# A change to a kernel

A Trainium2 kernel in Tile. Each change is traced through the code before it is run; then its result is given, and at the end why.

## The inputs

From the reference program:

~~~python
kernel_name = 'mk_adaln_d2_jaxref_r4_6d61d8'
~~~

The reference program's inputs, by name, type and shape:

~~~text
L0_attn_query: float32 [4, 2048, 256]
L0_attn_Wq: float32 [256, 256]
L0_attn_bq: float32 [256]
L0_attn_Wk: float32 [256, 256]
L0_attn_bk: float32 [256]
L0_attn_Wv: float32 [256, 256]
L0_attn_bv: float32 [256]
L0_attn_Wo: float32 [256, 256]
L0_attn_bo: float32 [256]
L0_attn_proj: float32 [16, 64, 16]
L0_ffn_Wr: float32 [48, 256]
L0_ffn_W1: float32 [48, 4, 256, 256]
L0_ffn_b1: float32 [48, 4, 256]
L0_ffn_W2: float32 [48, 4, 256, 64]
L0_ffn_b2: float32 [48, 4, 64]
L0_c: float32 [4, 256]
L0_wmod: float32 [256, 1536]
L1_attn_A_log: float32 [16, 256]
L1_attn_B: float32 [16, 256]
L1_attn_C: float32 [256, 16]
L1_attn_D: float32 [256]
L1_ffn_W_r: float32 [256, 256]
L1_ffn_W_k: float32 [256, 256]
L1_ffn_W_v: float32 [256, 256]
L1_ffn_mu_r: float32 [256]
L1_ffn_mu_k: float32 [256]
L1_c: float32 [4, 256]
L1_wmod: float32 [256, 1536]
~~~

## The kernel

This version passes the check below.

~~~python
from contextlib import ExitStack
import concourse.bass as bass
import concourse.tile as tile
from concourse import mybir
from concourse.masks import make_identity
from concourse._compat import with_exitstack
F32 = mybir.dt.float32
I32 = mybir.dt.int32
BF16 = mybir.dt.bfloat16
AF = mybir.ActivationFunctionType
ALU = mybir.AluOpType
AX = mybir.AxisListType
PSUM = bass.MemoryType.PSUM
DRAM = bass.MemoryType.DRAM
P = 128
B, N, D = 4, 2048, 256
H, DH, J = 16, 16, 64
NE, CAP, NS, M, KO = 48, 256, 4, 256, 64
T = B * N
NB = 4
NT = 4
KC = D // P
NST = 16
NCH = N // P
CG = 32
EPS_LN = 1e-5
EPS_FEAT = 1e-4
EPS_DEN = 0.01
RATIO = J ** -0.5
C_SEL, C_SLOT, C_EROW, C_IOTA, C_PAIR, C_SHIFT, C_LAG, C_SIGN, C_BACK, C_CARRY, C_TURN, C_END = \
    0, 8, 10, 58, 186, 314, 442, 571, 700, 702, 766, 894
class Net:
    def __init__(self, ctx, tc, a, out):
        self.ctx, self.tc, self.nc, self.a, self.out = ctx, tc, tc.nc, a, out
    def setup(self):
        nc, tc, a = self.nc, self.tc, self.a
        cp = self.cp = self.ctx.enter_context(tc.tile_pool(name="const", bufs=1))
        self.dram = self.ctx.enter_context(tc.tile_pool(name="dram", bufs=1, space=DRAM))
        self.stat = self.ctx.enter_context(tc.tile_pool(name="stat", bufs=2))
        self.x = cp.tile([P, T // P, D], F32, name="x")
        self.xs = []
        xv = a["x"].rearrange("(g t p) c -> g p t c", p=P, t=NT)
        for g in range(B * NB):
            xt = self.x[:, g * NT:(g + 1) * NT, :]
            nc.sync.dma_start(out=xt, in_=xv[g])
            self.xs.append(xt)
        self.cst = cp.tile([P, C_END], F32, name="cst")
        nc.scalar.dma_start(out=self.cst, in_=a["cst"])
        self.ident = cp.tile([P, P], F32, name="ident")
        make_identity(nc, self.ident)
        self.ones = cp.tile([P, P], F32, name="ones")
        nc.vector.memset(self.ones, 1.0)
        self.lneps = cp.tile([P, 1], F32, name="lneps")
        nc.vector.memset(self.lneps, EPS_LN)
        self.modT, self.sc = [], []
        with tc.tile_pool(name="modw", bufs=1) as mw, tc.tile_pool(name="modp", bufs=2, space=PSUM) as mp:
            for l in range(2):
                cT = mw.tile([P, KC, B], F32, name=f"cT{l}")
                nc.scalar.dma_start(out=cT, in_=a[f"c{l}"])
                sg = mw.tile([P, KC, B], F32, name=f"sg{l}")
                nc.scalar.activation(sg, cT, AF.Sigmoid)
                sc = cp.tile([P, KC, B], F32, name=f"sc{l}")
                nc.vector.tensor_mul(sc, cT, sg)
                wm = mw.tile([P, KC, 6 * D], F32, name=f"wm{l}")
                nc.scalar.dma_start(out=wm, in_=a[f"wmod{l}"])
                ps = mp.tile([P, 12, B], F32, name="ps_mod")
                for j in range(12):
                    for kc in range(KC):
                        nc.tensor.matmul(ps[:, j, :], wm[:, kc, j * P:(j + 1) * P], sc[:, kc, :],
                                         start=kc == 0, stop=kc == KC - 1)
                mt = cp.tile([P, 12, B], F32, name=f"modT{l}")
                nc.vector.tensor_copy(mt, ps)
                for j in (2, 8):
                    nc.vector.tensor_scalar(mt[:, j:j + 2, :], ps[:, j:j + 2, :], 1.0, None, ALU.add)
                self.clip(mw, mt[:, 4:6, :], ps[:, 4:6, :], [P, 2, B])
                self.modT.append(mt)
                self.sc.append(sc)
    def clip(self, pool, out, g, shape):
        nc = self.nc
        sign = pool.tile(shape, F32, name="clip_s")
        nc.vector.tensor_scalar(sign, g, 0.0, 2.0, ALU.is_ge, ALU.mult)
        mag = pool.tile(shape, F32, name="clip_m")
        nc.vector.tensor_copy(mag, g)
        nc.vector.scalar_tensor_tensor(mag, mag, -1.0, mag, ALU.mult, ALU.max)
        nc.vector.tensor_scalar(mag, mag, 0.25, None, ALU.max)
        nc.vector.scalar_tensor_tensor(out, sign, 1.0, mag, ALU.subtract, ALU.mult)
    def rows(self, pool, psum, l, idx, kind, name):
        nc = self.nc
        bc = pool.tile([P, B, D], F32, name=name, bufs=1)
        with self.tc.tile_pool(name=f"rows_{name}", bufs=1) as tmp:
            w = tmp.tile([P, KC, D], F32, name="wrow")
            nc.scalar.dma_start(out=w, in_=self.a[f"wmod{l}"][:, :, idx * D:(idx + 1) * D])
            sc = tmp.tile([P, KC, B, P], F32, name="scrow")
            nc.vector.tensor_copy(sc, self.sc[l].unsqueeze(3).to_broadcast([P, KC, B, P]))
            for b in range(B):
                ps = psum.tile([P, 512], F32, name="mm")
                for kc in range(KC):
                    nc.tensor.matmul(ps[:, 0:D], sc[:, kc, b, :], w[:, kc, :],
                                     start=kc == 0, stop=kc == KC - 1)
                if kind == "plus1":
                    nc.vector.tensor_scalar(bc[:, b, :], ps[:, 0:D], 1.0, None, ALU.add)
                elif kind == "clip":
                    self.clip(tmp, bc[:, b, :], ps[:, 0:D], [P, D])
                else:
                    nc.vector.tensor_copy(bc[:, b, :], ps[:, 0:D])
        return bc
    def norm_stats(self, b):
        nc = self.nc
        mv = self.stat.tile([P, NB * NT, 2], F32, name="mv")
        for g in range(NB):
            for i in range(NT):
                st = self.stat.tile([P, 6], F32, name="bnst", bufs=4)
                nc.vector.bn_stats(st, self.xs[b * NB + g][:, i, :])
                nc.vector.bn_aggr(mv[:, g * NT + i, :], st)
        sd = self.stat.tile([P, NB * NT], F32, name="sd")
        nc.scalar.activation(sd, mv[:, :, 1], AF.Sqrt, bias=self.lneps)
        rs = self.stat.tile([P, NB * NT], F32, name="rs")
        nc.vector.reciprocal(rs, sd)
        return mv, rs
    def norm_T(self, pool, psum, b, l, first, dst):
        nc = self.nc
        mv, rs = self.norm_stats(b)
        mt = self.modT[l]
        for g in range(NB):
            hT = dst(g)
            xh = pool.tile([P, NT, D], F32, name="xh", bufs=2)
            for i in range(NT):
                t = g * NT + i
                nc.vector.tensor_scalar(xh[:, i, :], self.xs[b * NB + g][:, i, :], mv[:, t, 0:1], rs[:, t:t + 1],
                                        ALU.subtract, ALU.mult)
            for kc in range(KC):
                ps = psum.tile([P, 512], F32, name="mm")
                for i in range(NT):
                    nc.tensor.transpose(ps[:, i * P:(i + 1) * P], xh[:, i, kc * P:(kc + 1) * P], self.ident)
                nc.scalar.activation(hT[:, kc, :], ps, AF.Identity,
                                     bias=mt[:, first + kc, b:b + 1], scale=mt[:, first + 2 + kc, b:b + 1])
            yield g
    def attention(self):
        nc, tc, a, ident, ones = self.nc, self.tc, self.a, self.ident, self.ones
        sel = self.cst[:, C_SEL:C_SEL + 8]
        with ExitStack() as own:
            def pool(name, bufs, **k):
                return own.enter_context(tc.tile_pool(name=name, bufs=bufs, **k))
            aw = pool("aw", 1)
            pmm = pool("pmm", 2, space=PSUM)
            ga = self.rows(aw, pmm, 0, 2, "clip", "ga")
            ab, a2, a3 = pool("ab", 1), pool("a2", 2), pool("a3", 3)
            pbig, pacc = pool("pbig", 2, space=PSUM), pool("pacc", 1, space=PSUM)
            W = {}
            for n in ("Wq", "Wk", "Wv", "Wo"):
                W[n] = aw.tile([P, KC, D], F32, name=n)
                nc.scalar.dma_start(out=W[n], in_=a[n])
            bqk = aw.tile([P, 2, KC], F32, name="bqk")
            nc.scalar.dma_start(out=bqk[:, 0, :], in_=a["bq"])
            nc.scalar.dma_start(out=bqk[:, 1, :], in_=a["bk"])
            bvo = aw.tile([P, 2, D], F32, name="bvo")
            nc.scalar.dma_start(out=bvo[:, 0, :], in_=a["bv"].partition_broadcast(P))
            nc.scalar.dma_start(out=bvo[:, 1, :], in_=a["bo"].partition_broadcast(P))
            pj = aw.tile([P, KC, 512], F32, name="pj")
            nc.scalar.dma_start(out=pj, in_=a["proj"])
            nc.vector.tensor_scalar(pj, pj, float(DH) ** -0.25, None, ALU.mult)
            epsc = aw.tile([P, P], F32, name="epsc")
            nc.vector.memset(epsc, EPS_FEAT)
            def project(hT, w, which, dst):
                sq = a2.tile([P, KC, 512], F32, name="sq")
                for mo in range(KC):
                    ps = pmm.tile([P, 512], F32, name="mm")
                    for kc in range(KC):
                        nc.tensor.matmul(ps, W[w][:, kc, mo * P:(mo + 1) * P], hT[:, kc, :],
                                         start=kc == 0, stop=kc == KC - 1)
                    bias = bqk[:, which, mo:mo + 1]
                    nc.scalar.activation(sq[:, mo, :], ps, AF.Square, bias=bias)
                    nc.vector.tensor_scalar(dst[:, mo, :], ps, bias, None, ALU.add)
                return sq
            def norms(sq, dst):
                ps = pmm.tile([P, 512], F32, name="mm")
                for i in range(NT):
                    for kc in range(KC):
                        c0 = i * H + kc * 8
                        nc.tensor.matmul(ps[:, c0:c0 + 8], sq[:, kc, i * P:(i + 1) * P], sel, start=True, stop=True)
                nc.vector.tensor_copy(dst, ps[:, 0:NT * H].rearrange("p (t h) -> p t h", h=H))
            def features(xT, i, bias):
                ps = pbig.tile([P, H, J], F32, name="big")
                for kc in range(KC):
                    nc.tensor.matmul(ps[:, kc * 8:(kc + 1) * 8, :], xT[:, kc, i * P:(i + 1) * P], pj[:, kc, :],
                                     start=True, stop=True)
                if callable(bias):
                    bias = bias(ps)
                e = a3.tile([P, H, J], F32, name="e")
                nc.vector.tensor_tensor(e, ps, bias.unsqueeze(2).to_broadcast([P, H, J]), ALU.subtract)
                nc.scalar.activation(e, e, AF.Exp)
                return e
            for b in range(B):
                hTs = []
                def block(g):
                    hTs.append(a2.tile([P, KC, 512], F32, name="hT"))
                    return hTs[-1]
                steps = self.norm_T(a2, pmm, b, 0, 0, block)
                qT = ab.tile([P, KC, N], F32, name="qT")
                qd = a2.tile([P, NB * NT, H], F32, name="qd")
                kT = ab.tile([P, KC, N], F32, name="kT")
                kd = a2.tile([P, NB * NT, H], F32, name="kd")
                va = ab.tile([P, NB * NT, 8, 33], F32, name="va")
                nc.gpsimd.memset(va[:, :, :, 32:33], 1.0)
                mk = a2.tile([P, 8, NB], F32, name="mk")
                for blk in range(NB):
                    next(steps)
                    hT = hTs[blk]
                    kblk = kT[:, :, blk * 512:(blk + 1) * 512]
                    norms(project(hT, "Wk", 1, kblk), kd[:, blk * NT:(blk + 1) * NT, :])
                    norms(project(hT, "Wq", 0, qT[:, :, blk * 512:(blk + 1) * 512]), qd[:, blk * NT:(blk + 1) * NT, :])
                    for i in range(NT):
                        ps = pmm.tile([P, 512], F32, name="mm")
                        t = blk * NT + i
                        for kc in range(KC):
                            nc.tensor.matmul(ps[:, 0:D], hT[:, kc, i * P:(i + 1) * P], W["Wv"][:, kc, :],
                                             start=kc == 0, stop=kc == KC - 1)
                        nc.vector.tensor_tensor(va[:, t, :, 0:32], ps[:, 0:D].rearrange("p (c d) -> p c d", d=32),
                                                bvo[:, 0, :].rearrange("p (c d) -> p c d", d=32), ALU.add)
                    for c in range(0, 8, 2):
                        ps = pbig.tile([P, 2, 512], F32, name="big")
                        for u in range(2):
                            cc = (c + u) % 4
                            nc.tensor.matmul(ps[:, u, :], pj[:, c // 4, cc * P:(cc + 1) * P], kblk[:, c // 4, :],
                                             start=True, stop=True)
                        nc.vector.tensor_reduce(mk[:, c:c + 2, blk], ps, AX.X, ALU.max)
                mk8 = a2.tile([P, 8], F32, name="mk8")
                nc.vector.tensor_reduce(mk8, mk, AX.X, ALU.max)
                ps = pmm.tile([P, 512], F32, name="mm")
                nc.tensor.transpose(ps[0:8, 0:P], mk8, ident)
                st = a2.tile([8, 2], F32, name="st")
                nc.vector.tensor_reduce(st, ps[0:8, 0:P].rearrange("p (i j) -> p i j", j=J), AX.X, ALU.max)
                se = a2.tile([8, 8, 2], F32, name="se")
                nc.vector.tensor_tensor(se, ident[0:8, 0:8].unsqueeze(2).to_broadcast([8, 8, 2]),
                                        st.unsqueeze(1).to_broadcast([8, 8, 2]), ALU.mult)
                ps = pmm.tile([P, 512], F32, name="mm")
                nc.tensor.matmul(ps[:, 0:H], ones[0:8, :], se.rearrange("p c i -> p (c i)"), start=True, stop=True)
                kb = a2.tile([P, NB * NT, H], F32, name="kb")
                nc.vector.tensor_tensor(kb, kd, ps[:, 0:H].unsqueeze(1).to_broadcast([P, NB * NT, H]), ALU.add)
                kvp = pacc.tile([P, 8, 33], F32, name="kvp")
                vsp = pacc.tile([P, 8, 33], F32, name="vsp")
                last = NB * NT - 1
                for t in range(NB * NT):
                    e = features(kT, t, kb[:, t, :]).rearrange("p h j -> p (h j)")
                    for c in range(8):
                        nc.tensor.matmul(kvp[:, c, :], e[:, c * P:(c + 1) * P], va[:, t, c, :],
                                         start=t == 0 and c == 0, stop=t == last and c == 7, skip_group_check=True)
                    nc.tensor.matmul(vsp, epsc, va[:, t, :, :], start=t == 0, stop=t == last)
                vs = a2.tile([P, 8, 33], F32, name="vs")
                nc.scalar.copy(vs, vsp)
                kv = a2.tile([P, 8, 34], F32, name="kv")
                nc.gpsimd.memset(kv, 0.0)
                for i in range(2):
                    r = slice(i * 64, (i + 1) * 64)
                    nc.vector.scalar_tensor_tensor(kv[r, :, i * 16:(i + 1) * 16], kvp[r, :, i * 16:(i + 1) * 16], RATIO,
                                                   vs[r, :, i * 16:(i + 1) * 16], ALU.mult, ALU.add)
                    nc.vector.scalar_tensor_tensor(kv[r, :, 32 + i:33 + i], kvp[r, :, 32:33], RATIO,
                                                   vs[r, :, 32:33], ALU.mult, ALU.add)
                ps = pmm.tile([P, 512], F32, name="mm")
                nc.tensor.matmul(ps[:, 0:272], epsc, kv.rearrange("p c d -> p (c d)"), start=True, stop=True)
                cv = a2.tile([P, 8, 34], F32, name="cv")
                nc.scalar.copy(cv, ps[:, 0:272].rearrange("p (c d) -> p c d", d=34))
                for blk in range(NB):
                    xt = self.xs[b * NB + blk]
                    for i in range(NT):
                        t = blk * NT + i
                        def bias(ps):
                            qm = a2.tile([P, H], F32, name="qm")
                            nc.vector.tensor_reduce(qm, ps, AX.X, ALU.max)
                            qb = a2.tile([P, H], F32, name="qb")
                            nc.vector.tensor_add(qb, qm, qd[:, t, :])
                            return qb
                        e = features(qT, t, bias).rearrange("p h j -> p (h j)")
                        pt = pbig.tile([P, 8, P], F32, name="big")
                        for c in range(8):
                            nc.tensor.transpose(pt[:, c, :], e[:, c * P:(c + 1) * P], ident)
                        eT = a2.tile([P, 8, P], F32, name="eT")
                        nc.scalar.copy(eT, pt)
                        ps = pmm.tile([P, 512], F32, name="mm")
                        for c in range(8):
                            nc.tensor.matmul(ps[:, c * 34:(c + 1) * 34], eT[:, c, :], kv[:, c, :], start=True, stop=True)
                        nd = a2.tile([P, 8, 34], F32, name="nd")
                        nc.vector.scalar_tensor_tensor(nd, ps[:, 0:272].rearrange("p (c d) -> p c d", d=34), RATIO,
                                                       cv, ALU.mult, ALU.add)
                        rd = a2.tile([P, 8, 2], F32, name="rd")
                        nc.vector.tensor_scalar(rd, nd[:, :, 32:34], EPS_DEN, None, ALU.max)
                        nc.vector.reciprocal(rd, rd)
                        o = a2.tile([P, 8, 2, DH], F32, name="o")
                        nc.vector.tensor_tensor(o, nd[:, :, 0:32].rearrange("p c (i d) -> p c i d", d=DH),
                                                rd.unsqueeze(3).to_broadcast([P, 8, 2, DH]), ALU.mult)
                        of = o.rearrange("p c i d -> p (c i d)")
                        ps = pmm.tile([P, 512], F32, name="mm")
                        for kc in range(KC):
                            nc.tensor.transpose(ps[:, kc * P:(kc + 1) * P], of[:, kc * P:(kc + 1) * P], ident)
                        oT = a2.tile([P, D], F32, name="oT")
                        nc.scalar.copy(oT, ps[:, 0:D])
                        ps = pmm.tile([P, 512], F32, name="mm")
                        for kc in range(KC):
                            nc.tensor.matmul(ps[:, 0:D], oT[:, kc * P:(kc + 1) * P], W["Wo"][:, kc, :],
                                             start=kc == 0, stop=kc == KC - 1)
                        y = a2.tile([P, D], F32, name="y")
                        nc.vector.tensor_tensor(y, ps[:, 0:D], bvo[:, 1, :], ALU.add)
                        nc.gpsimd.tensor_mul(y, y, ga[:, b, :])
                        nc.gpsimd.tensor_add(xt[:, i, :], xt[:, i, :], y)
    def experts(self):
        nc, tc, a, ident, ones = self.nc, self.tc, self.a, self.ident, self.ones
        cst = self.cst
        slot = cst[:, C_SLOT:C_SLOT + 2]
        iota = cst[:, C_IOTA:C_IOTA + P]
        HN = T // 2
        NBK = T // P
        hd = self.dram.tile([T, D], F32, name="hd")
        acc = self.dram.tile([T, D], F32, name="acc")
        tab = self.dram.tile([NE * NBK, 2 * P], F32, name="tab")
        cend = self.dram.tile([NE, NBK], F32, name="cend")
        with tc.tile_pool(name="ew", bufs=2) as ew, tc.tile_pool(name="ep", bufs=1) as ep:
            blk = ep.tile([P, 2, NE], F32, name="blk")
            ridx = ep.tile([P, 2, NE], I32, name="ridx")
            def weights(e):
                w1 = ew.tile([P, NS, KC, M], F32, name="w1")
                nc.sync.dma_start(out=w1, in_=a["W1"][e])
                w2 = ew.tile([P, NS, KC, KO], F32, name="w2")
                nc.sync.dma_start(out=w2, in_=a["W2"][e])
                b2 = ew.tile([1, D], F32, name="b2")
                nc.sync.dma_start(out=b2, in_=a["b2"][e:e + 1, :])
                return w1, w2, b2
            with tc.tile_pool(name="tk", bufs=1) as tk, tc.tile_pool(name="t2", bufs=2) as t2, \
                    tc.tile_pool(name="tp", bufs=3, space=PSUM) as tp:
                lg = tk.tile([P, HN], F32, name="lg")
                with tc.tile_pool(name="lnw", bufs=1) as lw:
                    cb = self.rows(lw, tp, 0, 4, "plus1", "cb")
                    sb = self.rows(lw, tp, 0, 3, "plain", "sb")
                    wr = lw.tile([P, KC, 64], F32, name="wr")
                    nc.scalar.dma_start(out=wr, in_=a["Wr"])
                    zero = lw.tile([P, NT, D], F32, name="zero")
                    nc.gpsimd.memset(zero, 0.0)
                    hv = hd.rearrange("(g t p) c -> g p t c", p=P, t=NT)
                    av = acc.rearrange("(g t p) c -> g p t c", p=P, t=NT)
                    for b in range(B):
                        mv, rs = self.norm_stats(b)
                        for g in range(NB):
                            n = b * NB + g
                            h = lw.tile([P, NT, D], F32, name="h", bufs=2)
                            for i in range(NT):
                                t = g * NT + i
                                nc.vector.scalar_tensor_tensor(h[:, i, :], self.xs[n][:, i, :], mv[:, t, 0:1],
                                                               cb[:, b, :], ALU.subtract, ALU.mult)
                                nc.vector.scalar_tensor_tensor(h[:, i, :], h[:, i, :], rs[:, t:t + 1],
                                                               sb[:, b, :], ALU.mult, ALU.add)
                            nc.sync.dma_start(out=hv[n], in_=h)
                            nc.scalar.dma_start(out=av[n], in_=zero)
                            hT = lw.tile([P, KC, 512], F32, name="hTe", bufs=2)
                            for kc in range(KC):
                                ps = tp.tile([P, 512], F32, name="mm")
                                for i in range(NT):
                                    nc.tensor.transpose(ps[:, i * P:(i + 1) * P], h[:, i, kc * P:(kc + 1) * P], ident)
                                nc.scalar.copy(hT[:, kc, :], ps)
                            r = slice(64 * (n // 8), 64 * (n // 8) + 64)
                            ps = tp.tile([P, 512], F32, name="mm")
                            for kc in range(KC):
                                nc.tensor.matmul(ps[r, :], wr[:, kc, :], hT[:, kc, :], start=kc == 0, stop=kc == KC - 1)
                            nc.scalar.activation(lg[r, (n % 8) * 512:(n % 8 + 1) * 512], ps[r, :], AF.Identity)
                with tc.tile_pool(name="tb", bufs=5) as tb:
                    def big(dt=F32):
                        return tb.tile([P, HN], dt, name="bigrow", tag="bigrow")
                    self.route(tk, t2, tp, big, lg, tab, cend)
                    cB = big()[:, 0:NE * NBK]
                    nc.sync.dma_start(out=cB, in_=cend.rearrange("e k -> (e k)").partition_broadcast(P))
                    for sh in range(2):
                        le = big()[:, 0:NE * NBK]
                        nc.vector.tensor_scalar(le, cB, slot[:, sh:sh + 1], None, ALU.is_le)
                        nc.vector.tensor_reduce(blk[:, sh, :], le.rearrange("p (e k) -> p e k", k=NBK), AX.X, ALU.add)
                        nc.vector.tensor_tensor(ridx[:, sh, :], blk[:, sh, :], cst[:, C_EROW:C_EROW + NE], ALU.add)
            with tc.tile_pool(name="e2", bufs=2) as e2, tc.tile_pool(name="e4", bufs=4) as e4, \
                    tc.tile_pool(name="gx", bufs=1) as gx, \
                    tc.tile_pool(name="pt", bufs=2, space=PSUM) as pt, \
                    tc.tile_pool(name="ph", bufs=3, space=PSUM) as ph, \
                    tc.tile_pool(name="py", bufs=2, space=PSUM) as py:
                b1 = gx.tile([P, NE, NS, KC], F32, name="b1")
                nc.scalar.dma_start(out=b1, in_=a["b1"])
                tok = gx.tile([P, 2, NE], I32, name="tok")
                wt = gx.tile([P, 2, NE], F32, name="wt")
                def find(e):
                    xg = []
                    for sh in range(2):
                        g = e4.tile([P, 2 * P], F32, name="g")
                        nc.gpsimd.indirect_dma_start(
                            out=g, out_offset=None, in_=tab[:, :],
                            in_offset=bass.IndirectOffsetOnAxis(ap=ridx[:, sh, e:e + 1], axis=0))
                        junk = e4.tile([P, P], F32, name="junk")
                        cnt = e4.tile([P, 1], F32, name="cnt")
                        nc.vector.tensor_scalar(junk, g[:, 0:P], slot[:, sh:sh + 1], None, ALU.is_le, ALU.add,
                                                accum_out=cnt)
                        nc.vector.scalar_tensor_tensor(tok[:, sh, e:e + 1], blk[:, sh, e:e + 1], float(P), cnt,
                                                       ALU.mult, ALU.add)
                        junk2 = e4.tile([P, P], F32, name="junk2")
                        nc.vector.scalar_tensor_tensor(junk2, iota, cnt, g[:, P:2 * P], ALU.is_equal, ALU.mult,
                                                       accum_out=wt[:, sh, e:e + 1])
                        x = e4.tile([P, D], F32, name="xg", bufs=6)
                        nc.gpsimd.indirect_dma_start(
                            out=x, out_offset=None, in_=hd[:, :],
                            in_offset=bass.IndirectOffsetOnAxis(ap=tok[:, sh, e:e + 1], axis=0))
                        xg.append(x)
                    return xg
                ahead = [find(0), find(1)]
                for e in range(NE):
                    if e == 4:
                        self.taps()
                    w1, w2, b2 = weights(e)
                    xg = ahead.pop(0)
                    if e + 2 < NE:
                        ahead.append(find(e + 2))
                    ps = pt.tile([P, KC, CAP], F32, name="xt")
                    for kc in range(KC):
                        for sh in range(2):
                            nc.tensor.transpose(ps[:, kc, sh * P:(sh + 1) * P], xg[sh][:, kc * P:(kc + 1) * P], ident)
                    xT = e2.tile([P, KC, CAP], F32, name="xT")
                    nc.vector.tensor_copy(xT, ps)
                    hg = e2.tile([P, NS, KC, CAP], F32, name="hg")
                    for s in range(NS):
                        ps = ph.tile([P, KC, CAP], F32, name="h")
                        for mo in range(KC):
                            for kc in range(KC):
                                nc.tensor.matmul(ps[:, mo, :], w1[:, s, kc, mo * P:(mo + 1) * P], xT[:, kc, :],
                                                 start=kc == 0, stop=kc == KC - 1)
                        for mo in range(KC):
                            nc.scalar.activation(hg[:, s, mo, :], ps[:, mo, :], AF.Gelu, bias=b1[:, e, s, mo:mo + 1])
                    ps = py.tile([P, 2, D], F32, name="y")
                    for sh in range(2):
                        for s in range(NS):
                            col = slice(s * KO, (s + 1) * KO)
                            nc.tensor.matmul(ps[:, sh, col], ones[0:1, :], b2[:, col], start=True, stop=False)
                            for mo in range(KC):
                                nc.tensor.matmul(ps[:, sh, col], hg[:, s, mo, sh * P:(sh + 1) * P], w2[:, s, mo, :],
                                                 start=False, stop=mo == KC - 1)
                    for sh in range(2):
                        ys = e4.tile([P, D], F32, name="ys")
                        nc.vector.tensor_scalar(ys, ps[:, sh, :], wt[:, sh, e:e + 1], None, ALU.mult)
                        nc.gpsimd.indirect_dma_start(
                            out=acc[:, :], out_offset=bass.IndirectOffsetOnAxis(ap=tok[:, sh, e:e + 1], axis=0),
                            in_=ys, in_offset=None, compute_op=ALU.add)
            with tc.tile_pool(name="er", bufs=3) as er, tc.tile_pool(name="epp", bufs=2, space=PSUM) as epp:
                gb = self.rows(er, epp, 0, 5, "clip", "gb")
                av = acc.rearrange("(g t p) c -> g p t c", p=P, t=NT)
                for n in range(B * NB):
                    r = er.tile([P, NT, D], F32, name="r")
                    nc.sync.dma_start(out=r, in_=av[n])
                    nc.vector.tensor_tensor(r, r, gb[:, n // NB, :].unsqueeze(1).to_broadcast([P, NT, D]), ALU.mult)
                    nc.gpsimd.tensor_add(self.xs[n], self.xs[n], r)
    def route(self, tk, t2, tp, big, lg, tab, cend):
        nc, ident, ones, cst = self.nc, self.ident, self.ones, self.cst
        pair = cst[:, C_PAIR:C_PAIR + P]
        shift = cst[:, C_SHIFT:C_SHIFT + P]
        NBK = T // P
        def cross(mat, col):
            ps = tp.tile([P, 512], F32, name="mm")
            nc.tensor.matmul(ps[:, 0:1], mat, col, start=True, stop=True)
            return ps[:, 0:1]
        def column(name):
            return t2.tile([P, 1], F32, name=name)
        mx = column("mx")
        nc.vector.tensor_reduce(mx, lg, AX.X, ALU.max)
        ps = tp.tile([P, 512], F32, name="mm")
        nc.tensor.transpose(ps[0:1, 0:P], mx, ident)
        mr = tk.tile([1, 2, P], F32, name="mr")
        nc.scalar.copy(mr[:, 0, :], ps[0:1, 0:P])
        for i in range(2):
            nc.vector.tensor_max(mr[:, 1, i * 64:(i + 1) * 64], mr[:, 0, 0:64], mr[:, 0, 64:P])
        ps = tp.tile([P, 512], F32, name="mm")
        nc.tensor.matmul(ps[:, 0:1], mr[:, 1, :], ones[0:1, 0:1], start=True, stop=True)
        nm = column("nm")
        nc.vector.tensor_scalar(nm, ps[:, 0:1], -1.0, None, ALU.mult)
        u = big()
        nc.scalar.activation(u, lg, AF.Exp, bias=nm)
        bits = lg.bitcast(I32)
        key = big(I32)
        nc.vector.tensor_scalar(key, bits, 31, -2147483648, ALU.arith_shift_right, ALU.bitwise_or)
        nc.vector.tensor_tensor(key, key, bits, ALU.bitwise_xor)
        half = big(I32)
        nc.vector.tensor_scalar(half, key, 16, None, ALU.logical_shift_right)
        hi = big()
        nc.vector.tensor_copy(hi, half)
        nc.vector.tensor_scalar(half, key, 65535, None, ALU.bitwise_and)
        lo = big()
        nc.vector.tensor_copy(lo, half)
        def largest(v, start):
            t = column("thr")
            nc.vector.memset(t, start)
            cand = column("cand")
            nc.vector.memset(cand, start + 32768.0)
            junk = tk.tile([P, T // 2], BF16, name="junkrow")
            for bit in range(15, -1, -1):
                cnt = column("cnt_r")
                nc.vector.tensor_scalar(junk, v, cand, None, ALU.is_ge, ALU.add, accum_out=cnt)
                tot = cross(pair, cnt)
                inc = column("inc")
                nc.vector.tensor_scalar(inc, tot, float(CAP), float(1 << bit), ALU.is_ge, ALU.mult)
                if bit:
                    cand = column("cand")
                    nc.vector.scalar_tensor_tensor(cand, inc, float(1 << (bit - 1)), t, ALU.add, ALU.add)
                tn = column("thr")
                nc.vector.tensor_add(tn, t, inc)
                t = tn
            return t
        t1 = largest(hi, 0.0)
        eq = big()
        nc.vector.tensor_scalar(eq, hi, t1, None, ALU.is_equal)
        v = big()
        nc.vector.scalar_tensor_tensor(v, lo, 1.0, eq, ALU.add, ALU.mult)
        nc.vector.tensor_scalar(eq, hi, t1, 70000.0, ALU.is_gt, ALU.mult)
        nc.vector.tensor_add(v, v, eq)
        t3 = largest(v, 1.0)
        ngt, neq, nsel, den = (column(n) for n in ("ngt", "neq", "nsel", "den"))
        gt = big()
        nc.vector.tensor_scalar(gt, v, t3, None, ALU.is_gt, ALU.add, accum_out=ngt)
        eq = big()
        nc.vector.tensor_scalar(eq, v, t3, None, ALU.is_equal, ALU.add, accum_out=neq)
        need = column("need")
        nc.vector.tensor_scalar(need, cross(pair, ngt), -1.0, float(CAP), ALU.mult, ALU.add)
        off = column("off")
        nc.vector.tensor_copy(off, cross(shift, neq))
        one = ones[:, 0:1].to_broadcast([P, T // 2])
        rank = big()
        nc.vector.tensor_tensor_scan(rank, one, eq, off, ALU.mult, ALU.add)
        nc.vector.scalar_tensor_tensor(eq, rank, need, eq, ALU.is_le, ALU.mult)
        sel = big()
        nc.vector.scalar_tensor_tensor(sel, gt, 1.0, eq, ALU.mult, ALU.add, accum_out=nsel)
        off = column("off")
        nc.vector.tensor_copy(off, cross(shift, nsel))
        cum = big()
        nc.vector.tensor_tensor_scan(cum, one, sel, off, ALU.mult, ALU.add)
        w = big()
        nc.vector.scalar_tensor_tensor(w, u, 1.0, sel, ALU.mult, ALU.mult, accum_out=den)
        rden = column("rden")
        nc.vector.reciprocal(rden, cross(pair, den))
        nc.vector.tensor_scalar(w, w, rden, None, ALU.mult)
        ce = tk.tile([P, NBK // 2], F32, name="ce")
        nc.vector.tensor_copy(ce, cum.rearrange("p (k i) -> p k i", i=P)[:, :, P - 1])
        tv = tab.rearrange("(e h k) c -> h e k c", e=NE, h=2)
        cv = cend.rearrange("e (h k) -> h e k", h=2)
        for h in range(2):
            r = slice(64 * h, 64 * h + NE)
            nc.sync.dma_start(out=cv[h], in_=ce[r, :])
            nc.sync.dma_start(out=tv[h][:, :, 0:P], in_=cum[r, :].rearrange("p (k i) -> p k i", i=P))
            nc.scalar.dma_start(out=tv[h][:, :, P:2 * P], in_=w[r, :].rearrange("p (k i) -> p k i", i=P))
    def taps(self):
        nc, tc, a = self.nc, self.tc, self.a
        self.kr = self.dram.tile([D, 2 * P], F32, name="kr")
        self.gk = self.dram.tile([D, NST, P], F32, name="gk")
        lag = self.cst[:, C_LAG:C_LAG + P + 1]
        sign = self.cst[:, C_SIGN:C_SIGN + P + 1]
        sh = [P, NST, P + 1]
        with tc.tile_pool(name="taps", bufs=1) as tp:
            ssm = tp.tile([P, 3, KC, NST], F32, name="ssm")
            for i, n in enumerate(("A_log", "Bs", "Cs")):
                nc.scalar.dma_start(out=ssm[:, i, :, :], in_=a[n])
            dd = tp.tile([P, KC], F32, name="dd")
            nc.scalar.dma_start(out=dd, in_=a["Dd"])
            cbw = tp.tile([P, KC, NST], F32, name="cbw")
            nc.vector.tensor_mul(cbw, ssm[:, 1, :, :], ssm[:, 2, :, :])
            for c in range(KC):
                e = tp.tile(sh, F32, name="etap")
                nc.vector.tensor_tensor(e, ssm[:, 0, c, :].unsqueeze(2).to_broadcast(sh),
                                        lag.unsqueeze(1).to_broadcast(sh), ALU.mult)
                nc.scalar.activation(e, e, AF.Exp)
                nc.vector.tensor_tensor(e, e, cbw[:, c, :].unsqueeze(2).to_broadcast(sh), ALU.mult)
                nc.vector.tensor_tensor(e, e, sign.unsqueeze(1).to_broadcast(sh), ALU.mult)
                k = tp.tile([P, 2 * P], F32, name="ktap")
                nc.gpsimd.memset(k, 0.0)
                nc.vector.tensor_reduce(k[:, P:2 * P], e[:, :, 0:P].rearrange("p s l -> p l s"), AX.X, ALU.add)
                nc.vector.tensor_tensor(k[:, P:P + 1], k[:, P:P + 1], dd[:, c:c + 1], ALU.add)
                nc.scalar.dma_start(out=self.kr[c * P:(c + 1) * P, :], in_=k)
                nc.scalar.dma_start(out=self.gk[c * P:(c + 1) * P, :, :], in_=e[:, :, 1:P + 1])
    def ssm(self):
        nc, tc, a, cst = self.nc, self.tc, self.a, self.cst
        carry = cst[:, C_CARRY:C_CARRY + T // P]
        with ExitStack() as own:
            def pool(name, bufs, **k):
                return own.enter_context(tc.tile_pool(name=name, bufs=bufs, **k))
            hp, gp = pool("sh", 1), pool("sg", 1)
            h = hp.tile([P, D, B, NCH + 1], F32, name="hch")
            nc.gpsimd.memset(h[:, :, :, 0:1], 0.0)
            pn = pool("pn", 1, space=PSUM)
            ga = self.rows(gp, pn, 1, 2, "clip", "ga1")
            with tc.tile_pool(name="sn", bufs=2) as sn:
                cb = self.rows(sn, pn, 1, 1, "plus1", "cb1")
                sb = self.rows(sn, pn, 1, 0, "plain", "sb1")
                for b in range(B):
                    mv, rs = self.norm_stats(b)
                    nb = self.stat.tile([P, NB * NT], F32, name="nb")
                    nc.vector.scalar_tensor_tensor(nb, mv[:, :, 0], -1.0, rs, ALU.mult, ALU.mult)
                    for g in range(NB):
                        xh = sn.tile([P, NT, D], F32, name="xh")
                        for i in range(NT):
                            t = g * NT + i
                            nc.scalar.activation(xh[:, i, :], self.xs[b * NB + g][:, i, :], AF.Identity,
                                                 bias=nb[:, t:t + 1], scale=rs[:, t:t + 1])
                        for i in range(0, NT, 2):
                            ps = pn.tile([P, 2, D], F32, name="turn")
                            nc.tensor.matmul(ps, cst[:, C_TURN:C_TURN + P], xh[:, i:i + 2, :], start=True, stop=True)
                            k = 1 + g * NT + i
                            hm = sn.tile([P, 2, D], F32, name="hm")
                            nc.vector.tensor_tensor(hm, ps, cb[:, b, :].unsqueeze(1).to_broadcast([P, 2, D]), ALU.mult)
                            nc.vector.tensor_tensor(h[:, :, b, k:k + 2].rearrange("p c t -> p t c"), hm,
                                                    sb[:, b, :].unsqueeze(1).to_broadcast([P, 2, D]), ALU.add)
            tt, s2 = pool("tt", 5), pool("s2", 2)
            py, pst = pool("py", 5, space=PSUM), pool("pst", 1, space=PSUM)
            dk = gp.tile([P, D // 4], F32, name="dk")
            nc.scalar.dma_start(out=dk, in_=a["A_quad"])
            nc.scalar.activation(dk, dk, AF.Exp, scale=float(P))
            NG = CG // 4
            for G in range(D // CG):
                c0 = G * CG
                taps = []
                for q in range(4):
                    t = tt.tile([P, 8, P], F32, name="tap")
                    src = bass.AP(tensor=self.kr.tensor, offset=self.kr.offset + (c0 + q * 8) * 2 * P + 1,
                                  ap=[[1, P], [2 * P, 8], [1, P]])
                    nc.sync.dma_start(out=t, in_=src)
                    taps.append(t)
                gt = s2.tile([P, NG, P], F32, name="gt")
                for j in range(4):
                    nc.sync.dma_start(out=gt[32 * j:32 * j + NST, :, :],
                                      in_=self.gk[c0 + j:c0 + CG:4, :, :].rearrange("g s l -> s g l"))
                rt = s2.tile([P, (CG + 1) * NST], F32, name="rt")
                nc.scalar.dma_start(
                    out=rt, in_=a["A_row"][c0 * NST:(c0 + CG + 1) * NST].partition_broadcast(P))
                nc.scalar.activation(rt, rt, AF.Exp, scale=cst[:, C_BACK:C_BACK + 1])
                nc.vector.tensor_scalar(rt, rt, cst[:, C_BACK + 1:C_BACK + 2], None, ALU.mult)
                ps = pst.tile([P, NG, B, NCH], F32, name="st")
                for g in range(NG):
                    for j in range(4):
                        c = 4 * g + j
                        nc.tensor.matmul(ps[32 * j:32 * (j + 1), g, :, :], rt[:, c * NST:c * NST + 32],
                                         h[:, c0 + c, :, 0:NCH], start=g == 0, stop=g == NG - 1, skip_group_check=True)
                d0 = s2.tile([P, NG, T // P], F32, name="d0")
                nc.vector.tensor_tensor(d0, dk[:, G * NG:(G + 1) * NG].unsqueeze(2).to_broadcast([P, NG, T // P]),
                                        carry.unsqueeze(1).to_broadcast([P, NG, T // P]), ALU.mult)
                st = s2.tile([P, NG, B, NCH], F32, name="stt")
                nc.vector.tensor_tensor_scan(st.rearrange("p g b k -> p (g b k)"), d0.rearrange("p g k -> p (g k)"),
                                             ps.rearrange("p g b k -> p (g b k)"), 0.0, ALU.mult, ALU.add)
                ys = [py.tile([P, NG, B, NCH], F32, name="y") for _ in range(4)]
                for j in range(4):
                    for g in range(NG):
                        c = 4 * g + j
                        nc.tensor.matmul(ys[j][:, g, :, :], taps[c // 8][:, c % 8, :], h[:, c0 + c, :, 1:NCH + 1],
                                         start=g == 0, stop=False, skip_group_check=True)
                for g in range(NG):
                    for j in range(4):
                        r = slice(32 * j, 32 * j + NST)
                        nc.tensor.matmul(ys[j][:, g, :, :], gt[r, g, :], st[r, g, :, :],
                                         start=False, stop=g == NG - 1, skip_group_check=True)
                for j in range(4):
                    yo = s2.tile([P, NG, B, NCH], F32, name="yo")
                    gac = ga[:, :, c0 + j:c0 + CG:4].rearrange("p b g -> p g b")
                    nc.vector.tensor_tensor(yo, ys[j], gac.unsqueeze(3).to_broadcast([P, NG, B, NCH]), ALU.mult)
                    xc = self.x[:, :, c0 + j:c0 + CG:4].rearrange("p k g -> p g k")
                    nc.vector.tensor_tensor(xc, xc, yo.rearrange("p g b k -> p g (b k)"), ALU.add)
    def mix(self):
        nc, tc, a = self.nc, self.tc, self.a
        with ExitStack() as own:
            def pool(name, bufs, **k):
                return own.enter_context(tc.tile_pool(name=name, bufs=bufs, **k))
            lw = pool("lw", 1)
            pm = pool("pm", 4, space=PSUM)
            gb = self.rows(lw, pm, 1, 5, "clip", "gb1")
            lh, l2 = pool("lh", 2), pool("l2", 2)
            W = {}
            for n in ("W_r", "W_k", "W_v"):
                W[n] = lw.tile([P, KC, D], F32, name=n)
                nc.scalar.dma_start(out=W[n], in_=a[n])
            mu = lw.tile([P, 2, KC], F32, name="mu")
            nc.scalar.dma_start(out=mu[:, 0, :], in_=a["mu_r"])
            nc.scalar.dma_start(out=mu[:, 1, :], in_=a["mu_k"])
            for b in range(B):
                hT = lh.tile([P, KC, N + 1], F32, name="hT1")
                nc.gpsimd.memset(hT[:, :, 0:1], 0.0)
                list(self.norm_T(l2, pm, b, 1, 6, lambda g: hT[:, :, 1 + g * 512:1 + (g + 1) * 512]))
                for blk in range(NB):
                    xt = self.xs[b * NB + blk]
                    prev = hT[:, :, blk * 512:(blk + 1) * 512]
                    dl = l2.tile([P, KC, 512], F32, name="dl")
                    nc.gpsimd.tensor_sub(dl, hT[:, :, blk * 512 + 1:(blk + 1) * 512 + 1], prev)
                    xrk = []
                    for w in range(2):
                        xm = l2.tile([P, KC, 512], F32, name=f"xm{w}")
                        for kc in range(KC):
                            nc.vector.scalar_tensor_tensor(xm[:, kc, :], dl[:, kc, :], mu[:, w, kc:kc + 1],
                                                           prev[:, kc, :], ALU.mult, ALU.add)
                        xrk.append(xm)
                    xr, xk = xrk
                    ka = l2.tile([P, KC, 512], F32, name="ka")
                    for mo in range(KC):
                        ps = pm.tile([P, 512], F32, name="mm")
                        for kc in range(KC):
                            nc.tensor.matmul(ps, W["W_k"][:, kc, mo * P:(mo + 1) * P], xk[:, kc, :],
                                             start=kc == 0, stop=kc == KC - 1)
                        nc.scalar.activation(ka[:, mo, :], ps, AF.Relu)
                        nc.gpsimd.tensor_mul(ka[:, mo, :], ka[:, mo, :], ka[:, mo, :])
                    ob = l2.tile([P, NT, D], F32, name="ob")
                    for i in range(NT):
                        ps = pm.tile([P, 512], F32, name="mm")
                        for j, (l, w) in enumerate(((xr, "W_r"), (ka, "W_v"))):
                            for kc in range(KC):
                                nc.tensor.matmul(ps[:, j * D:(j + 1) * D], l[:, kc, i * P:(i + 1) * P], W[w][:, kc, :],
                                                 start=kc == 0, stop=kc == KC - 1)
                        r = l2.tile([P, D], F32, name="r")
                        nc.scalar.activation(r, ps[:, 0:D], AF.Sigmoid)
                        nc.vector.tensor_tensor(ob[:, i, :], ps[:, D:2 * D], r, ALU.mult)
                        nc.gpsimd.tensor_mul(ob[:, i, :], ob[:, i, :], gb[:, b, :])
                        nc.gpsimd.tensor_add(ob[:, i, :], ob[:, i, :], xt[:, i, :])
                    n = b * NB + blk
                    nc.sync.dma_start(out=self.out.rearrange("(g t p) c -> g p t c", p=P, t=NT)[n], in_=ob)
@with_exitstack
def adaln_kernel(ctx: ExitStack, tc: tile.TileContext, a, out):
    net = Net(ctx, tc, a, out)
    net.setup()
    net.attention()
    net.experts()
    net.ssm()
    net.mix()
def _arrays(i):
    import numpy as np
    def f(n):
        return np.asarray(i[n])
    def halves(w, n=P):
        return np.ascontiguousarray(np.moveaxis(w.reshape(KC, n, -1), 1, 0)).reshape((n, KC) + w.shape[1:])
    out = {"x": f("L0_attn_query").reshape(T, D)}
    for n, src in (("Wq", "L0_attn_Wq"), ("Wk", "L0_attn_Wk"), ("Wv", "L0_attn_Wv"), ("Wo", "L0_attn_Wo"),
                   ("W_r", "L1_ffn_W_r"), ("W_k", "L1_ffn_W_k"), ("W_v", "L1_ffn_W_v")):
        out[n] = halves(f(src).T)
    for n in ("bq", "bk"):
        out[n] = halves(f("L0_attn_" + n))
    for n in ("bv", "bo"):
        out[n] = f("L0_attn_" + n)
    proj = f("L0_attn_proj")
    pj = np.zeros((KC, 8, DH, 8, J), proj.dtype)
    for h in range(H):
        pj[h // 8, h % 8, :, h % 8, :] = proj[h].T
    out["proj"] = np.ascontiguousarray(np.moveaxis(pj.reshape(KC, P, 8 * J), 1, 0))
    wr = np.zeros((D, 64), np.float32)
    wr[:, 0:NE] = f("L0_ffn_Wr").T
    out["Wr"] = halves(wr)
    out["W1"] = np.ascontiguousarray(f("L0_ffn_W1").reshape(NE, NS, KC, P, M).transpose(0, 3, 1, 2, 4))
    out["W2"] = np.ascontiguousarray(f("L0_ffn_W2").reshape(NE, NS, KC, P, KO).transpose(0, 3, 1, 2, 4))
    out["b1"] = np.ascontiguousarray(f("L0_ffn_b1").reshape(NE, NS, KC, P).transpose(3, 0, 1, 2))
    out["b2"] = f("L0_ffn_b2").reshape(NE, D)
    for l in range(2):
        out[f"c{l}"] = halves(f(f"L{l}_c").T)
        out[f"wmod{l}"] = halves(f(f"L{l}_wmod"))
    al = f("L1_attn_A_log")
    out["A_log"] = halves(al.T)
    out["A_row"] = np.append(al.T.reshape(-1), np.zeros(NST, al.dtype))
    aq = np.zeros((4, 32, D // 4), al.dtype)
    aq[:, 0:NST, :] = al.reshape(NST, D // 4, 4).transpose(2, 0, 1)
    out["A_quad"] = aq.reshape(P, D // 4)
    out["Bs"] = halves(f("L1_attn_B").T)
    out["Cs"] = halves(f("L1_attn_C"))
    out["Dd"] = halves(f("L1_attn_D"))
    out["mu_r"] = halves(f("L1_ffn_mu_r"))
    out["mu_k"] = halves(f("L1_ffn_mu_k"))
    p = np.arange(P)
    cst = np.zeros((P, C_END), np.float32)
    cst[:, C_SEL:C_SEL + 8] = 0.5 * DH ** -0.5 * (p[:, None] // DH == np.arange(8)[None, :])
    cst[:, C_SLOT:C_SLOT + 2] = p[:, None] + P * np.arange(2)[None, :]
    cst[:, C_EROW:C_EROW + NE] = (T // P) * np.arange(NE)[None, :]
    cst[:, C_IOTA:C_IOTA + P] = p[None, :]
    cst[:, C_PAIR:C_PAIR + P] = p[:, None] % 64 == p[None, :] % 64
    cst[:, C_SHIFT:C_SHIFT + P] = p[:, None] + 64 == p[None, :]
    lag = np.arange(P + 1)
    cst[:, C_LAG:C_LAG + P + 1] = lag[None, :]
    cst[:, C_SIGN:C_SIGN + P + 1] = 1.0 - 2.0 * (lag % 2)[None, :]
    cst[:, C_BACK] = p
    cst[:, C_BACK + 1] = 1.0 - 2.0 * (p % 2)
    cst[:, C_TURN:C_TURN + P] = p[:, None] + p[None, :] == P - 1
    cst[:, C_CARRY:C_CARRY + T // P] = (np.arange(T // P) % NCH > 0)[None, :] * (p % 32 < NST)[:, None]
    out["cst"] = cst
    return {n: np.ascontiguousarray(v) for n, v in out.items()}
def _program(arrays, body=adaln_kernel):
    import concourse.bacc as _bacc
    nc = _bacc.Bacc("TRN2", target_bir_lowering=False, num_devices=1)
    args = {n: nc.dram_tensor(f"in_{n}_dram", v.shape, mybir.dt.from_np(v.dtype), kind="ExternalInput").ap()
            for n, v in arrays.items()}
    out = nc.dram_tensor("out_0_dram", (T, D), F32, kind="ExternalOutput").ap()
    with tile.TileContext(nc) as tc:
        body(tc, args, out)
    return nc
def kernel(**inputs):
    from concourse.bass_utils import run_bass_kernel_spmd as _run
    arrays = _arrays(inputs)
    nc = _program(arrays)
    r = _run(nc, [{f"in_{n}_dram": v for n, v in arrays.items()}], core_ids=[0])
    return r.results[0]["out_0_dram"].reshape(B, N, D)
~~~

## The check

Each version is built for the chip and then run in the instruction-level simulator with its race detector on. The run must end, and the outputs must be finite and agree with the reference within bounds. A version can fail by a data race, a semaphore race, a deadlock, NaN or inf, wrong values, a read of memory that it has not written, or a refusal by the build. The simulator fills memory that was never written with NaN and refuses most reads of bytes that still belong to an earlier tile. Tile gives a tile its slot at its first write; tiles of one tag take their slots in the order in which the code first writes them, while other ready work may be reordered; a deadlock over slots is found when the kernel is built. The race detector takes semaphore waits and drains, with what follows from them, as order. Queue order serves between TensorE's matmuls and transposes, except in the row-tile case below; on another engine it does not order a compute instruction's write after an earlier compute instruction's read, whatever the distance. It also counts as data races, when nothing orders them, two engines on one PSUM bank and 32-partition quadrant, reads included; two matmuls from different row tiles of one tiling mode into one bank and quadrant; and two Pool instructions in which different Q7 cores both read or both write the same 16 partitions, the cores being counted from each operand's start partition. A wait on an engine's compute instruction covers its earlier compute instructions. Most reads of SBUF or PSUM bytes last written under another tensor's name are refused, padding included.

## Change 1, to the kernel above

~~~diff
--- before.py
+++ after.py
@@ -614,9 +614,10 @@
                 taps = []
                 for q in range(4):
                     t = tt.tile([P, 8, P], F32, name="tap")
-                    src = bass.AP(tensor=self.kr.tensor, offset=self.kr.offset + (c0 + q * 8) * 2 * P + 1,
-                                  ap=[[1, P], [2 * P, 8], [1, P]])
-                    nc.sync.dma_start(out=t, in_=src)
+                    src = bass.AP(tensor=self.kr.tensor, offset=self.kr.offset + (c0 + q * 8) * 2 * P + 65,
+                                  ap=[[1, 64], [2 * P, 8], [1, P]])
+                    nc.sync.dma_start(out=t[64:P, :, :], in_=src)
+                    nc.scalar.copy(t[0:64, :, 64:P], t[64:P, :, 0:64])
                     taps.append(t)
                 gt = s2.tile([P, NG, P], F32, name="gt")
                 for j in range(4):
@@ -640,16 +641,26 @@
                 nc.vector.tensor_tensor_scan(st.rearrange("p g b k -> p (g b k)"), d0.rearrange("p g k -> p (g k)"),
                                              ps.rearrange("p g b k -> p (g b k)"), 0.0, ALU.mult, ALU.add)
                 ys = [py.tile([P, NG, B, NCH], F32, name="y") for _ in range(4)]
-                for j in range(4):
+                def tri(j, g, rows, out):
+                    c = 4 * g + j
+                    nc.tensor.matmul(ys[j][out, g, :, :], taps[c // 8][rows, c % 8, out],
+                                     h[rows, c0 + c, :, 1:NCH + 1], start=(j, out.start) not in begun,
+                                     stop=False, skip_group_check=True)
+                    begun.add((j, out.start))
+                begun = set()
+                late, early = slice(0, 64), slice(64, P)
+                early_o, late_o = slice(0, 64), slice(64, P)
+                for u, v in ((0, 1), (2, 3), (1, 0), (3, 2)):
                     for g in range(NG):
-                        c = 4 * g + j
-                        nc.tensor.matmul(ys[j][:, g, :, :], taps[c // 8][:, c % 8, :], h[:, c0 + c, :, 1:NCH + 1],
-                                         start=g == 0, stop=False, skip_group_check=True)
+                        tri(u, g, late, late_o)
+                        tri(v, g, early, early_o)
+                        tri(v, g, early, late_o)
                 for g in range(NG):
                     for j in range(4):
                         r = slice(32 * j, 32 * j + NST)
-                        nc.tensor.matmul(ys[j][:, g, :, :], gt[r, g, :], st[r, g, :, :],
-                                         start=False, stop=g == NG - 1, skip_group_check=True)
+                        for o in (early_o, late_o):
+                            nc.tensor.matmul(ys[j][o, g, :, :], gt[r, g, o], st[r, g, :, :],
+                                             start=False, stop=g == NG - 1, skip_group_check=True)
                 for j in range(4):
                     yo = s2.tile([P, NG, B, NCH], F32, name="yo")
                     gac = ga[:, :, c0 + j:c0 + CG:4].rearrange("p b g -> p g b")
~~~

### Trace

1. The diff, hunk by hunk.
- Hunk 1: each `tap` tile (pool `tt`, 5 slots, shape [128, 8, 128]) is now loaded only on partitions 64..127, from `kr` at offset +65 with 64 rows. A new `nc.scalar.copy` fills `t[0:64, :, 64:P]` from `t[64:P, :, 0:64]`. The block `t[0:64, :, 0:64]` gets no write.
- Hunk 2a: the K=128 tap matmul into `ys[j]` (pool `py`, tag `y`, 5 slots) becomes three K=64, M=64 matmuls through `tri`, with `start` taken from the set `begun`, in the order (u, v) = (0,1), (2,3), (1,0), (3,2).
- Hunk 2b: each carry matmul is split into two M=64 matmuls, on output partitions 0..63 and 64..127.

2. What the old tap tile held. The source pattern gave t[p, c, l] = kr[c, 1 + p + l]. In `taps`, `nc.gpsimd.memset(k, 0.0)` zeroes the row and the reduce fills `k[:, P:2 * P]`, so columns 0..127 of `kr` are zero. For p < 64 and l < 64 the index is at most 1 + 63 + 63 = 127, so that block was all zero and can be dropped from the product.

3. The new load and copy. Partition 64 + p' receives kr[c, 65 + p' + l], equal to 1 + (64 + p') + l, the old value. The largest index is 65 + 63 + 127 = 255, inside the 256-column row, also for the last channel (c0 = 224, q = 3, c = 255). The copy puts t[64 + p, c, l'] = kr[c, 65 + p + l'] into t[p, c, 64 + l'], whose old value was kr[c, 1 + p + 64 + l']. The two agree. Source and destination lie on different partitions and do not overlap. Whether ScalarE may read from partition 64 and write from partition 0 in one instruction, the Trainium skill does not say; this stays an open build risk. Its ScalarE neighbours, the `A_row` DMA issue and the `Exp` on `rt`, touch other tiles.

4. Is the unwritten block read? `tri` reads `taps[c // 8][rows, c % 8, out]` with (rows, out) = (0:64, 64:128), (64:128, 0:64) and (64:128, 64:128). The first comes from the copy, the other two from the DMA. The pair (0:64, 0:64) never occurs, so no NaN and no stale bytes enter. `h[rows, ...]` starts on the same partition as the stationary operand in every call.

5. Coverage of the sum. Tile j must get all three blocks for g = 0..7. As v it gets (early, early_o) and (early, late_o); as u it gets (late, late_o). The u values are 0, 2, 1, 3 and the v values 1, 3, 0, 2, so every tile gets all three blocks once.

6. The `start` flags. Each `ys[j]` is 8 × 4 × 16 = 512 fp32, exactly one 2 KiB bank. The Trainium skill, "PSUM — Partial Sum Buffer", states that a first matmul clears the written-bits of the whole bank on the quadrants it writes, and that later ones overwrite where the bit is clear and add where it is set.
- Pass (0,1), g = 0: `tri(0, 0, late, late_o)` has key (0, 64), start, clears quadrants 2-3 of `ys[0]`. Keys (1, 0) and (1, 64) start both halves of `ys[1]`. For g = 1..7 no start; the columns are clear and get overwritten.
- Pass (2,3) does the same for `ys[2]` and `ys[3]`.
- Pass (1,0), g = 0: key (1, 64) is begun, so it adds. `tri(0, 0, early, early_o)` has the new key (0, 0) and clears quadrants 0-1 only, leaving the sums in quadrants 2-3. `tri(0, 0, early, late_o)` adds.
- Pass (3,2) mirrors this. `begun` is rebuilt for each G. The arithmetic is right if the writes are ordered.

7. Which PE tiles write which bank? A K=64 operand at partition 0 is row tile 0, one at partition 64 is row tile 64; all `tri` matmuls use the same 64×64 tiling. Writers by bank and quadrant:
- `ys[0]`, quadrants 2-3: row tile 0 in pass (0,1), row tile 64 in pass (1,0).
- `ys[1]`, quadrants 2-3: row tile 64 in pass (0,1), row tile 0 in pass (1,0).
- `ys[2]` and `ys[3]`, quadrants 2-3: the same pattern in passes (2,3) and (3,2).
- Quadrants 0-1 of each tile are written by row tile 64 only.
Within one pass the two row tiles go to different banks. Across passes, both row tiles write the same bank and quadrants, the same columns too.

8. Does anything order those pairs? Take `tri(1, 7, early, late_o)`, the last matmul of pass (0,1), and `tri(1, 0, late, late_o)`, the first of pass (1,0). Between them lie the 24 matmuls of pass (2,3), all in the same tiling. The check accepts queue order between TensorE instructions except across row tiles, and counts only semaphore waits and drains otherwise; distance does not count. The PSUM page says different row tiles cannot access one bank at the same time and that software must synchronise them. Tile gives two TensorE instructions queue order only. The loop contains no drain and no manual wait.

9. Could a wait on another engine carry the order? Such a wait would need to follow an instruction that itself waited on pass (0,1). Pass (1,0) reads `taps[0..3]` and `h`, all already consumed in pass (0,1): for j = 0 and 1, c = 4g + j reaches c // 8 = 0..3 over g = 0..7. Its outputs `ys[1]` and `ys[0]` were first written in pass (0,1), so no slot wait is left. The slot waits of `ys[2]` and `ys[3]` in pass (2,3) depend on VectorE reads of the previous group, which precede this group's matmuls; at G = 0 four of the five slots are simply free. The scan that makes `st` waits on the `pst` matmuls, issued before any `tri`. No chain leads from pass (0,1) to pass (1,0), so the pair is unordered from G = 0 on.

10. The carry matmuls. For tile j both halves use row tile 32j with K = 16, a different tiling from the 64-row one, and the four row tiles go to four separate banks. `gt[r, g, o]` reads partitions 32j..32j+15, which the DMA wrote. `start=False` adds onto set bits in every column. Nothing new arises among these.

11. Slots and space. Pool sizes are unchanged: 4 live `tap` tiles of 5 slots, 4 live `y` tiles of 5. The first writes of `y` now come in the order 0, 1, 2, 3 (pass (0,1): 0 then 1; pass (2,3): 2 then 3), and all free after the `yo` reads, which need no further `y` slot. No cycle forms.

12. Weighing. Values, coverage and start flags hold, and no unwritten byte is read. A refusal of the cross-partition ScalarE copy or of the split groups would come first but is only possible. The write of quadrants 2-3 of one `ys` bank from row tiles 0 and 64 of one tiling, with no wait or drain between, is present on every schedule in the first group of `ssm`. The forecast is a PSUM bank conflict reported as a data race.

Verdict before the run: it fails with a data race (chance of passing: 17 in 100).

### Result

The version failed with a data race.

~~~text
PsumBankConflict: PSUM bank conflict (core 0): PE WRITE(y_13225) and the earlier PE WRITE(y_13225) both use PSUM bank 6, partitions 64-95, and nothing orders them: the earlier instruction is PE instruction #5455 and engine PE is only synchronized with PE instructions through #5402. PSUM collision: two Tensor Engine matmuls from different row tiles (stationary operands at SBUF partitions 64 and 0, tiling mode 64x64) write the same PSUM bank quadrant (partitions 64-127 and 64-127) without ordering. The PE array runs different row tiles of one tiling mode concurrently; on trn2 this is NRT error 1004 (PSUM_COLLISION) at 4 or more fp32 columns per matmul and silently wrong sums at 1-2 columns.
Prior Instruction I-13251 :  PE Matmult out=[dt.float32@y_13225_set+33216:[[512, 64], [1, 64]]] in=[dt.float32@hch_12583_set+1116085:[[17408, 64], [17, 4], [1, 16]], dt.float32@tap_13175_set+66240:[[1024, 64], [1, 64]]] start_tensor_calc=False stop_tensor_calc=False tile_size=(64, 64) tile_position=(64, 64) 
Current Instruction I-13276 :  PE Matmult out=[dt.float32@y_13225_set+32768:[[512, 64], [1, 64]]] in=[dt.float32@hch_12583_set+69:[[17408, 64], [17, 4], [1, 16]], dt.float32@tap_13166_set+192:[[1024, 64], [1, 64]]] start_tensor_calc=False stop_tensor_calc=False tile_size=(64, 64) tile_position=(0, 64) 
~~~

## Trying a fix

Steps 7 to 9 found this fault. The prior matmul, position (64, 64), and the current one, position (0, 64), are both 64x64 tiles and write partitions 64-127 of y_13225; PE is ordered only through #5402. A repair must leave one row tile per bank quadrant: one 128-row matmul for the late outputs.

~~~diff
--- before.py
+++ after.py
@@ -649,11 +649,10 @@
                     begun.add((j, out.start))
                 begun = set()
-                late, early = slice(0, 64), slice(64, P)
+                whole, early = slice(0, P), slice(64, P)
                 early_o, late_o = slice(0, 64), slice(64, P)
                 for u, v in ((0, 1), (2, 3), (1, 0), (3, 2)):
                     for g in range(NG):
-                        tri(u, g, late, late_o)
+                        tri(u, g, whole, late_o)
                         tri(v, g, early, early_o)
-                        tri(v, g, early, late_o)
                 for g in range(NG):
                     for j in range(4):
~~~

Quadrants 2-3 of each bank now receive tap products only from 128x64 tiles and quadrants 0-1 only from 64x64 tiles at row 64, so the reported pair is gone. The zero block stays unloaded and unread, and each half is started once per tile. The split carry matmuls use another tiling mode and one row tile per bank. Their 16-row, 64-column shape is the main risk that the first fault may have hidden; values and space should hold. Chance of passing: 90 in 100.

The patched version passed the check.

The pass confirms values, start flags and the 16-row, 64-column carry shape; the patched version was not run on a chip. It cures the fault: row tile 0 of the 64x64 mode is gone. It gives up the row split of the late outputs and keeps the halved load and skipped block. "A repair must leave one row tile per bank quadrant" is too strong: a wait or drain between the passes would also satisfy the check.

## Why change 1 failed

The rule comes from the check: two matmuls from different row tiles of one tiling mode may not write one PSUM bank and quadrant unless a wait or drain orders them. The Trainium skill, "PSUM — Partial Sum Buffer", likewise leaves this to software. Before the change each tap matmul had K = 128, so a single row tile. The skill reports error 1004 when such writes overlap on trn2; whether they still overlap across 24 matmuls is unsettled.

The trace in hindsight. The forecast was right. Step 8 decided it, naming the reported pair, and step 9's "unordered from G = 0 on" holds.

Step 9 has a false remark: "four of the five slots are simply free". At G = 0 all five are free before pass (0,1), and three when `ys[2]` is first written.

Step 8 took Tile's queue-only ordering as given; the message confirms it. The doubt of step 3 is settled for the build and the simulator: the cross-partition `nc.scalar.copy` was accepted, and the patched version, which keeps it and the shortened load, agreed with the reference. The three-block schedule of steps 5 and 6 was never itself compared: the first run stopped at the conflict, and the patched version merges two of the blocks.

To carry over. When a K = 128 matmul is split into row tiles, list for each PSUM bank and quadrant every row tile that writes it over the whole loop, not only neighbours. Two row tiles of one tiling mode on one bank and quadrant need a wait or drain for the check, however far apart they are issued.
